# A change to a kernel

A Trainium2 kernel in Tile. Each change is traced through the code before it is run; then its result is given, and at the end why.

## The inputs

From the reference program:

~~~python
kernel_name = 'mk_gnn_preln_d4_gnn_r8_9f9e7b'
~~~

The reference program's inputs, by name, type and shape:

~~~text
x: float32 [512, 512]
src: int32 [16384]
dst: int32 [16384]
L0_gnn_Wq: float32 [512, 512]
L0_gnn_bq: float32 [512]
L0_gnn_Wk: float32 [512, 512]
L0_gnn_bk: float32 [512]
L0_gnn_Wv: float32 [512, 512]
L0_gnn_bv: float32 [512]
L0_gnn_Wo: float32 [512, 512]
L0_gnn_bo: float32 [512]
L0_gnn_W1: float32 [512, 1024]
L0_gnn_b1: float32 [1024]
L0_gnn_W2: float32 [1024, 512]
L0_gnn_b2: float32 [512]
L0_gnn_g1: float32 [512]
L0_gnn_be1: float32 [512]
L0_gnn_g2: float32 [512]
L0_gnn_be2: float32 [512]
L1_gnn_wc: float32 [512, 512]
L1_gnn_wn: float32 [512, 512]
L1_gnn_bias: float32 [512]
L2_gnn_gate_W: float32 [512, 4]
L2_gnn_gate_b: float32 [4]
L2_gnn_Wl: float32 [4, 2, 512, 512]
L2_gnn_bl: float32 [4, 2, 512]
L2_gnn_Wr: float32 [4, 2, 512, 512]
L3_gnn_W: float32 [512, 512]
L3_gnn_b: float32 [512]
~~~

## The kernel

This version passes the check below. Parts that the changes do not touch are left out, as marked.

~~~python
from contextlib import ExitStack
import concourse.bass as bass
import concourse.tile as tile
from concourse import mybir
from concourse.masks import make_identity
from concourse._compat import with_exitstack
F32 = mybir.dt.float32
F16 = mybir.dt.float16
BF16 = mybir.dt.bfloat16
R = mybir.dt.float32r
I32 = mybir.dt.int32
AF = mybir.ActivationFunctionType
ALU = mybir.AluOpType
AX = mybir.AxisListType
PSUM = bass.MemoryType.PSUM
P = 128
N = 512
D = 512
E = 16384
NB = N // P
KB = D // P
H = 8
HD = D // H
FF = 2 * D
FB = FF // P
NX = 4
NCH = E // P
# ... lines 28 to 33 stand in the diff
    x, src, dst, Wq, bq, Wk, bk, Wv, bv, Wo, bo, W1, b1, W2, b2, g1, be1, g2, be2,
    wc, wn, bias1, gate_W, gate_b, Wl, bl, Wr, W3, b3, out,
):
    nc = tc.nc
    const = ctx.enter_context(tc.tile_pool(name="const", bufs=1))
    wpool = ctx.enter_context(tc.tile_pool(name="wpool", bufs=5))
    bcp = ctx.enter_context(tc.tile_pool(name="bcp", bufs=6))
    small = ctx.enter_context(tc.tile_pool(name="small", bufs=4))
    rows = ctx.enter_context(tc.tile_pool(name="rows", bufs=2))
    ps_mm = tc.alloc_tile_pool(name="ps_mm", bufs=2, space=PSUM)
    ps_lo = tc.alloc_tile_pool(name="ps_lo", bufs=2, space=PSUM)
    ps_sc = tc.alloc_tile_pool(name="ps_sc", bufs=1, space=PSUM)
    banks = [(ps_mm, "mm"), (ps_mm, "mm"), (ps_lo, "lo")]
    taken = [0]
    def bank(name):
        pool, tag = banks[taken[0] % len(banks)]
        taken[0] += 1
        return pool.tile([P, 512], F32, tag=tag, name=name)
    nc.scalar.preload_act_table_set("natural_log_exp_and_others")
    sd_i = const.tile([P, 2, NCH], I32, name="sd_i")
    xs = const.tile([P, NB, D], F32, name="xs")
# ... lines 55 to 59 left out
    BQ, BK, B1, BL, G1, BE1 = 0, 4, 8, 16, 32, 36
    def load_vecs():
        at = 0
# ... lines 63 to 72 left out
        t = bcp.tile([P, 512], F32, tag="bc", name=name)
# ... lines 74 to 76 left out
    wq = load_w(Wq, "wq", nc.scalar)
# ... lines 78 to 88 left out
    g1_b, be1_b = load_bc(g1, "g1_b"), load_bc(be1, "be1_b")
    w1 = [load_w(W1[:, i * 512:(i + 1) * 512], f"w1_{i}") for i in range(2)]
    w2 = [load_w(W2[i * 512:(i + 1) * 512, :], f"w2_{i}") for i in range(2)]
    b2_b, g2_b, be2_b = load_bc(b2, "b2_b"), load_bc(g2, "g2_b"), load_bc(be2, "be2_b")
    ones = const.tile([P, 1], F32, name="ones")
    nc.vector.memset(ones, 1.0)
    iota_h = const.tile([P, M], F16, name="iota_h")
    iota8 = const.tile([P, P, 8], F16, name="iota8")
    with tc.tile_pool(name="iotap", bufs=1) as iotap:
        iota8_i = iotap.tile([P, P, 8], I32, name="iota8_i")
        nc.gpsimd.iota(iota8_i, pattern=[[1, P], [0, 8]], base=0, channel_multiplier=0)
        nc.vector.tensor_copy(iota8, iota8_i)
        iota_i = iotap.tile([P, M], I32, name="iota_i")
        nc.gpsimd.iota(iota_i, pattern=[[1, M]], base=0, channel_multiplier=0)
# ... lines 103 to 105 left out
    minus_r = const.tile([P, P], R, name="minus_r")
    nc.vector.tensor_scalar(minus_r, ident, -1.0, None, op0=ALU.mult)
    ones_f = const.tile([P, P], F32, name="ones_f")
    nc.vector.memset(ones_f, 1.0)
    ones_r = const.tile([P, P], R, name="ones_r")
    nc.vector.tensor_copy(ones_r, ones_f)
    tri_i = const.tile([P, NX, NX], I32, name="tri_i")
    nc.gpsimd.iota(tri_i, pattern=[[1, NX], [-1, NX]], base=0, channel_multiplier=0)
    tri = const.tile([P, NX, NX], F32, name="tri")
    nc.vector.tensor_scalar(tri, tri_i, 0.0, None, op0=ALU.is_gt)
    h = const.tile([P, NB, D], F32, name="h")
    hT = const.tile([P, KB, N], F32, name="hT")
# ... lines 118 to 123 left out
    def rsqrt_end(ve, r0, n, name):
# ... lines 125 to 127 left out
        nc.vector.tensor_scalar(t, t, -0.5, 1.5, op0=ALU.mult, op1=ALU.add)
        rs = small.tile([P, n], F32, tag=f"rs{n}", name=f"rs_{name}")
        nc.vector.tensor_mul(rs, t, r0)
        return rs
    def stats_begin(some, name):
        n = len(some)
        mv = small.tile([P, n, 2], F32, tag=f"mv{n}", name=f"mv_{name}")
        for i, row in enumerate(some):
            st = small.tile([P, 6], F32, tag="st", name=f"st_{name}_{i}")
            nc.vector.bn_stats(st, row)
            nc.vector.bn_aggr(mv[:, i, :], st)
        ve = small.tile([P, n], F32, tag=f"ve{n}", name=f"ve_{name}")
        nc.vector.tensor_scalar(ve, mv[:, :, 1], EPS, None, op0=ALU.add)
        return mv, rsqrt_begin(ve, n, name)
    def stats_end(begun):
        return begun[0], rsqrt_end(*begun[1])
    def stats(some, name):
        return stats_end(stats_begin(some, name))
    def norm_relu_begin(blocks, name):
        mv, begun = stats_begin([xs[:, b, :] for b in blocks], f"{name}{blocks[0]}")
        ts = []
        for i, b in enumerate(blocks):
            t = rows.tile([P, D], F32, tag="r0", name=f"nr_{name}{b}")
            nc.vector.tensor_scalar(t, xs[:, b, :], mv[:, i, 0:1], 0.0, op0=ALU.subtract, op1=ALU.max)
            ts.append(t)
        return ts, begun
    def norm_relu_end(blocks, name, begun, first=None):
        rs = rsqrt_end(*begun[1])
        for i, b in enumerate(blocks):
            nc.scalar.activation(h[:, b, :], begun[0][i], AF.Copy, scale=rs[:, i:i + 1])
            if first is not None:
                nc.scalar.activation(first, begun[0][i], AF.Copy, scale=rs[:, i:i + 1])
    def norm_relu(blocks, name, first=None):
        norm_relu_end(blocks, name, norm_relu_begin(blocks, name), first)
    def turn(dst_t, src_t, b, name):
        p = bank(f"tp_{name}{b}")
        for k in range(KB):
            nc.tensor.transpose(p[:, k * P:(k + 1) * P], src_t[:, b, k * P:(k + 1) * P], ident)
        nc.scalar.copy(dst_t[:, :, b * P:(b + 1) * P], p.rearrange("p (k n) -> p k n", k=KB))
    def mm(p, pairs):
        for i, (a, c) in enumerate(pairs):
            nc.tensor.matmul(p, a, c, start=(i == 0), stop=(i == len(pairs) - 1))
    def blk(t, k, j):
        return t[:, k, j * P:(j + 1) * P]
    vecs = const.tile([P, 40], F32, name="vecs")
    ffp = tc.alloc_tile_pool(name="ffp", bufs=1)
    att = tc.alloc_tile_pool(name="att", bufs=1)
# ... lines 175 to 182 stand in the diff
    C = deg_p.tile([P, NB, N], R, name="C")
    ideg_b = deg_p.tile([P, N], F32, name="ideg_b")
    cnt = deg_p.tile([P, NB], F32, name="cnt")
    ct_p = tc.alloc_tile_pool(name="ct_p", bufs=1, side="right")
    CT = ct_p.tile([P, NB, N], R, name="CT")
    W = N // 2
    LEFT, RIGHT = slice(0, W), slice(W, N)
    def first_norm(blocks, begun):
        mv, rs = stats_end(begun)
        nb = small.tile([P, 2], F32, tag="nb", name=f"nb{blocks[0]}")
        nc.vector.scalar_tensor_tensor(nb, mv[:, :, 0], -1.0, rs, op0=ALU.mult, op1=ALU.mult)
        for i, b in enumerate(blocks):
            nc.scalar.activation(h[:, b, :], xs[:, b, :], AF.Relu, bias=nb[:, i:i + 1], scale=rs[:, i:i + 1])
    def project_mm(w, off, j, cols):
        p = bank(f"pqk{off}_{j}_{cols.start}")[:, :W]
        mm(p, [(blk(w, k, j), hT[:, k, cols]) for k in range(KB)])
        return p
    def project_out(p, t, off, j, cols):
        nc.scalar.activation(t[:, j, cols], p, AF.Identity, bias=vecs[:, off + j:off + j + 1])
    def project(w, t, off, j, cols):
        project_out(project_mm(w, off, j, cols), t, off, j, cols)
    AHEAD = 12
    cps = ps_lo.tile([P, M], F32, tag="lo", name="cps")
# ... lines 206 to 208 left out
    def row_act(c):
        if c < NCH and c % 16 in (5, 10, 15):
            dist = ohp.tile([P, M], F16, tag="dist", bufs=2, name=f"dist{c}")
            nc.scalar.activation(dist, iota_h, AF.Abs, bias=nsrc[:, c:c + 1])
            by_act[c] = ohp.tile([P, M], BF16, tag="oha", bufs=5, name=f"oha{c}")
            nc.scalar.activation(by_act[c], dist, AF.Relu, bias=dw_f[:, c:c + 1], scale=ndw[:, c:c + 1])
    def count(c):
        if c % 8 == 0:
            ohd[0] = ohp.tile([P, P, 8], F16, tag="ohd", bufs=3, name=f"ohd{c}")
            nc.vector.tensor_tensor(ohd[0], iota8, dlow_h[:, None, c:c + 8].to_broadcast([P, P, 8]), op=ALU.is_equal)
        if c in by_act:
            ohs = by_act.pop(c)
        else:
            ohs = ohp.tile([P, M], BF16, tag="ohs", name=f"ohs{c}")
            nc.vector.tensor_scalar(ohs, iota_h, src_f[:, c:c + 1], dw_f[:, c:c + 1],
                                    op0=ALU.is_equal, op1=ALU.mult)
        nc.tensor.matmul(cps, ohd[0][:, :, c % 8], ohs, start=(c == 0), stop=(c == NCH - 1))
    def turn_vecs():
        pv = bank("pv")
        nc.tensor.transpose(pv[:, :40], vec_r, ident[:40, :40])
        nc.scalar.copy(vecs, pv[:, :40])
# ... lines 230 to 236 stand in the diff
        for j in range(KB):
            for g in range(2):
                o = g * HD
# ... lines 240 to 255 stand in the diff
        for g in (slice(0, 4), slice(4, 8)):
# ... lines 257 to 285 stand in the diff
        if b == 0:
            aps[hf] = [ps_lo.tile([P, 2, W], F32, tag="lo", name=f"aps{hf}_{k}") for k in range(2)]
        for j in range(KB):
# ... lines 289 to 302 stand in the diff
            nc.tensor.matmul(p, blk(hT, k, b), wv[:, k, :], start=(k == 0), stop=(k == KB - 1))
# ... lines 304 to 313 stand in the diff
        for k in range(2):
            nc.scalar.copy(qT[:, 2 * k:2 * k + 2, hf * W:(hf + 1) * W], aps[hf][k])
    def wo_mm(b, p, ks):
        for k in ks:
            nc.tensor.matmul(p, blk(qT, k, b), wo[:, k, :], start=(k == 0), stop=(k == KB - 1))
    def residual(p, b, name):
        y = rows.tile([P, D], F32, tag="r0", name=f"{name}{b}")
        nc.vector.tensor_add(y, p, h[:, b, :])
        return y
    def count_turn(b):
        p = bank(f"pc{b}")
        for j in range(NB):
            nc.tensor.transpose(p[:, j * P:(j + 1) * P], blk(CT, j, b).bitcast(F32), ident)
        return lambda: nc.scalar.activation(C[:, b, :], p, AF.Copy, accum_out=cnt[:, b:b + 1])
    def norm1(b, y, mv, rs, i=0):
        nc.vector.tensor_scalar(h[:, b, :], y, mv[:, i, 0:1], rs[:, i:i + 1], op0=ALU.subtract, op1=ALU.mult)
    def turn1(hf):
        ps = [bank(f"tp_h1_{hf}_{i}").rearrange("p (k n) -> p k n", k=2) for i in range(2)]
        for i in range(2):
            for k in range(KB):
                nc.tensor.transpose(ps[k // 2][:, k % 2, i * P:(i + 1) * P], h[:, 2 * hf + i, k * P:(k + 1) * P], ident)
        for k in range(KB):
            nc.scalar.activation(hT[:, k, hf * W:(hf + 1) * W], ps[k // 2][:, k % 2, :], AF.Identity,
                                 bias=vecs[:, BE1 + k:BE1 + k + 1], scale=vecs[:, G1 + k:G1 + k + 1])
    def affine1(b):
        nc.vector.tensor_mul(h[:, b, :], h[:, b, :], g1_b)
        nc.vector.tensor_add(h[:, b, :], h[:, b, :], be1_b)
    ffT = {}
    def ff_up_mm(hf, f):
        if f == 0:
            ffT[hf] = ffp.tile([P, FB, W], F32, tag="ffT", name=f"ffT{hf}")
        p = bank(f"pff{hf}_{f}").rearrange("p (i n) -> p i n", i=2)
        for i in range(2):
            mm(p[:, i, :], [(blk(w1[f // 4], k, (f + i) % 4), hT[:, k, hf * W:(hf + 1) * W]) for k in range(KB)])
        return p
    def ff_up_out(hf, f, p):
        for i in range(2):
            nc.scalar.activation(ffT[hf][:, f + i, :], p[:, i, :], AF.Relu,
                                 bias=vecs[:, B1 + f + i:B1 + f + i + 1])
    def ff_up(hf, f):
        ff_up_out(hf, f, ff_up_mm(hf, f))
    def ff_down(b, p, fs):
        c = (b % 2) * P
        for f in fs:
            nc.tensor.matmul(p, ffT[b // 2][:, f, c:c + P], w2[f // 4][:, f % 4, :], start=(f == 0), stop=(f == FB - 1))
    def norm2_a(b, y):
        mv, begun = stats_begin([y], f"l2_{b}")
        t = rows.tile([P, D], F32, tag="r1", name=f"t2_{b}")
        nc.vector.scalar_tensor_tensor(t, y, mv[:, 0, 0:1], g2_b, op0=ALU.subtract, op1=ALU.mult)
        return t, begun
    def norm2_b(b, t, begun):
        rs = rsqrt_end(*begun)
        nc.vector.scalar_tensor_tensor(xs[:, b, :], t, rs, xs[:, b, :], op0=ALU.mult, op1=ALU.add)
        return norm_relu_begin((b,), "n1_")
    def norm2_c(b, begun):
        norm_relu_end((b,), "n1_", begun)
    def add_be2(b):
# ... lines 371 to 377 stand in the diff
                nc.vector.tensor_scalar(di[:, g, :], vi, at, (1 << DIGIT) - 1,
                                        op0=ALU.logical_shift_right, op1=ALU.bitwise_and)
            else:
                nc.vector.tensor_scalar(di[:, g, :], vi, at, None, op0=ALU.logical_shift_right)
                nc.vector.tensor_reduce(top, di[:, g, :], axis=AX.X, op=ALU.max)
# ... lines 383 to 389 stand in the diff
        nc.vector.tensor_reduce(most, sq, axis=AX.X, op=ALU.max)
        nc.vector.tensor_scalar(deg[:, NB + 1:NB + 2], most, 2.0 ** 34, float(4 * E), op0=ALU.is_ge, op1=ALU.mult)
    def check_mm():
        pall = bank("pall")
        nc.tensor.matmul(pall[:1, :NB + 2], ones, deg, start=True, stop=True)
        return pall
    def check_out(pall):
        total = const.tile([1, 1], F32, name="total")
        nc.vector.tensor_reduce(total, pall[:1, :NB + 2], axis=AX.X, op=ALU.add)
        nc.vector.tensor_scalar(flag, total, float(E), None, op0=ALU.not_equal)
    ET = mybir.EngineType
    with tc.manual_schedule(engines={ET.PE, ET.DVE, ET.Activation}):
        pk = {}
        first = [(wk, kT, BK, j, LEFT) if i == 0 else (wq, qT, BQ, j, LEFT) for j in range(KB) for i in range(2)]
        first += [(wk, kT, BK, j, RIGHT) for j in range(2)]
        slow_i = const.tile([P, NCH], I32, name="slow_i")
        nc.vector.tensor_scalar(slow_i, sd_i[:, 0, :], M - 1, None, op0=ALU.bitwise_and)
        src_f = const.tile([P, NCH], F32, name="src_f")
        nc.vector.tensor_copy(src_f, slow_i)
        dlow_i = const.tile([P, NCH], I32, name="dlow_i")
# ... lines 410 to 412 left out
        shi = const.tile([P, NCH], I32, name="shi")
        nc.vector.tensor_scalar(shi, sd_i[:, 0, :], 8, None, op0=ALU.logical_shift_right)
        dw_i = const.tile([P, NCH], I32, name="dw_i")
        nc.vector.tensor_scalar(dw_i, sd_i[:, 1, :], 7, None, op0=ALU.logical_shift_right)
        nc.vector.scalar_tensor_tensor(dw_i, dw_i, 2.0, shi, op0=ALU.mult, op1=ALU.add)
        nc.vector.tensor_scalar(dw_i, dw_i, float(DIGIT), 127.0, op0=ALU.mult, op1=ALU.add)
# ... lines 419 to 421 left out
        nc.vector.tensor_scalar(nsrc, src_f, -1.0, None, op0=ALU.mult)
        ndw = const.tile([P, NCH], F32, name="ndw")
        nc.vector.tensor_scalar(ndw, dw_f, -1.0, None, op0=ALU.mult)
        for c in range(NCH):
# ... lines 426 to 439 left out
            if c in (27, 30):
                turn(hT, h, 2 + (c - 27) // 3, "h0_")
            i, at = divmod(c - 17, 9)
            if 0 <= i < len(first):
                w, t, off, j, cols = first[i]
                if at == 0:
                    pk[i] = project_mm(w, off, j, cols)
                elif at == 5:
                    project_out(pk[i], t, off, j, cols)
            if c == NCH - 8:
                scores(0)
            if c >= 3:
                row_act(c + AHEAD)
            count(c)
        ohp.release()
        soft = tc.alloc_tile_pool(name="soft", bufs=2, reuse_waits="tile")
        vi = soft.tile([P, M], I32, tag="vi", bufs=1, name="vi")
# ... lines 457 to 627 stand in the diff
            begun.append((y, stats_begin([y], f"l1_{2 + i}")))
        for i in range(2):
            y, st = begun[i]
            mv, rs = stats_end(st)
# ... lines 632 to 651 stand in the diff
        ideg = const.tile([P, NB], F32, name="ideg")
        icnt = const.tile([P, NB], F32, name="icnt")
        nanf = const.tile([P, NB], F32, name="nanf")
        nc.vector.tensor_scalar(ideg, deg[:, :NB], 1.0, None, op0=ALU.max)
        nc.vector.reciprocal(ideg, ideg)
        isd1 = const.tile([P, NB], F32, name="isd1")
        nc.vector.tensor_scalar(isd1, deg[:, :NB], 1.0, None, op0=ALU.add)
        rs4 = rsqrt_end(*rsqrt_begin(isd1, NB, "isd"))
        isd = const.tile([P, NB], F32, name="isd")
        nc.vector.tensor_copy(isd, rs4)
        nc.vector.tensor_scalar(icnt, cnt, 1.0, None, op0=ALU.max)
        nc.vector.reciprocal(icnt, icnt)
        nc.vector.reciprocal(nanf, cnt)
        nc.vector.tensor_scalar(nanf, nanf, 0.0, None, op0=ALU.mult)
        ff_up(1, 4)
        ff_up(1, 6)
        banks[:] = [(ps_mm, "mm")]
        turn(hT, h, 0, "h2_")
        turn(hT, h, 1, "h2_")
        banks[:] = [(ps_x, "x")]
        p2, p3 = bank("pf22"), bank("pf23")
        ff_down(2, p2, range(FB))
        y = residual(p2, 2, "y2")
        n1 = norm2_b(2, *norm2_a(2, y))
        norm2_c(2, n1)
        ff_down(3, p3, range(FB))
        y23 = residual(p3, 3, "y2")
    soft.release()
    att.release()
    ps_x.release()
    ps_lo.release()
    ps_mm.release()
    ps = tc.alloc_tile_pool(name="ps", bufs=8, space=PSUM, reuse_waits="tile")
    banks[:] = [(ps, "ps")]
    ffp.release()
    def split_hi(hi, lo, full):
        nc.scalar.copy(hi, full)
# ... lines 689 to 695 left out
    def quarter(t, a, b):
        return t[:, 2 * a:2 * a + 2, W * b:W * (b + 1)]
# ... lines 698 to 723 left out
    def product(p, i, some, fresh=False):
        for m in range(2):
            for l, r in some:
                for k in range(2):
                    nc.tensor.matmul(p[:, m, :], l[i][:, k, m * P:(m + 1) * P], r[i][:, k, :], start=fresh,
                                     stop=(k == 1), skip_group_check=True)
                    fresh = False
    def plus(x, p, y=None):
        t = uu.tile([P, 2, W], F32, tag="u", name="u_sum") if y is None else y
        nc.vector.tensor_add(t, p, x)
        return t
    def seven(name, terms, first, result):
        pa, pb, pc = (halves(f"{name}_{i}") for i in "abc")
# ... lines 737 to 750 left out
    def sums_tile(name):
        return ws.tile([P, 3, 2, W], F32, tag="ws", name=f"ws_{name}")
    def weights0(e):
        l = []
        for nm, src_w in (("wr0", Wr), ("wl0", Wl)):
            w = load_w(src_w[e, 0], f"{nm}_{e}")
            l.append(left_sums(w, sums_tile(f"{nm}_{e}")))
# ... lines 758 to 760 left out
    pair = main.tile([P, 2, NB, D], F32, tag="pair", name="pair")
    beta = pair.bitcast(R)
    hs = main.tile([P, 2, NB, D], R, tag="hs", name="hs")
    def beta_quarter(i, j, value):
        return split_hi(*(beta[:, g, 2 * i:2 * i + 2, j * W:(j + 1) * W] for g in range(2)), value)
    def add_bias1(b):
        nc.vector.tensor_add(xs[:, b, :], xs[:, b, :], bias1_b)
    def alpha_mm(b):
        p = bank(f"pal{b}")
        mm(p, [(blk(hT, k, b), wcs[:, k, :]) for k in range(KB)])
        return lambda: nc.vector.tensor_add(xs[:, b, :], p, xs[:, b, :])
    def gamma_mm(b, p=None, some=range(NB)):
        p = bank(f"psu{b}") if p is None else p
        for j in some:
            for i in range(2):
                nc.tensor.matmul(p, blk(CT, j, b), beta[:, i, j, :], start=(j == 0 and i == 0),
                                 stop=(j == NB - 1 and i == 1))
        return lambda: nc.vector.scalar_tensor_tensor(xs[:, b, :], p, icnt[:, b:b + 1], xs[:, b, :],
                                                      op0=ALU.mult, op1=ALU.add)
# ... lines 780 to 785 left out
    def turn_pe(b):
# ... lines 787 to 789 left out
        return lambda: nc.scalar.copy(hT[:, :, b * P:(b + 1) * P], p.rearrange("p (k n) -> p k n", k=KB))
    def gates_mm(b):
        mm(pg[:, b * NX:(b + 1) * NX], [(blk(hT, k, b), gw[:, k, :]) for k in range(KB)])
    def around_mm(b):
        for k in range(KB):
            for i in range(2):
                nc.tensor.matmul(pag[k], blk(hs[:, i, :, :], b, k), C[:, b, :], start=(b == 0 and i == 0),
                                 stop=(b == NB - 1 and i == 1))
    with tc.manual_schedule(engines={ET.PE, ET.DVE, ET.Activation}):
        RB, rb = right_steps(wns, sums_tile("wns"))
        ub, last = (uu.tile([P, 2, W], F32, tag="u", name=n) for n in ("u_first", "u_last"))
# ... lines 801 to 807 left out
        nc.scalar.copy(ub, ba)
        a3 = norm2_a(3, y23)
        al = [alpha_mm(0)]
        turn(hT, h, 2, "h2_")
        n3 = norm2_b(3, *a3)
        al.append(alpha_mm(1))
        norm2_c(3, n3)
# ... lines 815 to 832 left out
        al.append(alpha_mm(2))
# ... lines 834 to 848 left out
        al.append(alpha_mm(3))
# ... lines 850 to 859 left out
        psu.append(gamma_mm(3, p3, (0, 1)))
# ... lines 861 to 895 left out
        spair = main.tile([P, 2, NB, D], F32, tag="pair", name="sums")
        sums = spair.rearrange("p g s (k n) -> p g s k n", k=2)
        agT = main.tile([P, KB, N], F32, tag="agT", name="agT")
        XR = [right_sums(hT, sums[:, 0, 0:3], sums[:, 0, 3])]
        for k in range(KB):
            nc.vector.tensor_mul(agT[:, k, :], pag[k], ideg_b)
        XR.append(right_sums(agT, sums[:, 1, 0:3], sums[:, 1, 3]))
# ... lines 903 to 905 left out
    def copied(p):
        t = uu.tile([P, 2, W], F32, tag="u", name="u_first")
        nc.scalar.copy(t, p)
# ... lines 909 to 917 left out
    def hidden(e, ws0):
        eT = two.tile([P, KB, N], F32, tag="eT", name=f"eT{e}")
        def result(i, j, value):
            v = value(None)
            for m in range(2):
                o = BL + e * KB + 2 * i + m
                nc.scalar.activation(eT[:, 2 * i + m, j * W:(j + 1) * W], v[:, m, :], AF.Relu, bias=vecs[:, o:o + 1])
        seven(f"pe{e}", [(ws0[0], XR[0]), (ws0[1], XR[1])], copied, result)
        eTs[e] = eT
    def gates():
        lg = main.tile([P, NB, NX], F32, name="lg")
        nc.vector.tensor_add(lg, pg[:, :NB * NX].rearrange("p (b e) -> p b e", e=NX),
                             gb[:, None, :].to_broadcast([P, NB, NX]))
        rank = main.tile([P, NB, NX], F32, name="rank")
        for b in range(NB):
            lj = lg[:, b, None, :].to_broadcast([P, NX, NX])
            li = lg[:, b, :, None].to_broadcast([P, NX, NX])
            ra = small.tile([P, NX, NX], F32, tag="ra", name=f"ra{b}")
            rb = small.tile([P, NX, NX], F32, tag="rb", name=f"rb{b}")
            nc.vector.tensor_tensor(ra, lj, li, op=ALU.is_gt)
            nc.vector.tensor_tensor(rb, lj, li, op=ALU.is_equal)
            nc.vector.tensor_mul(rb, rb, tri)
            nc.vector.tensor_add(ra, ra, rb)
            nc.vector.tensor_reduce(rank[:, b, :], ra, axis=AX.X, op=ALU.add)
# ... lines 942 to 944 left out
        nc.vector.tensor_sub(gt, lg, g4[:, :, None].to_broadcast([P, NB, NX]))
        nc.scalar.activation(gt, gt, AF.Exp)
        z4 = main.tile([P, NB], F32, name="z4")
        nc.vector.tensor_reduce(z4, gt, axis=AX.X, op=ALU.add)
        nc.vector.reciprocal(z4, z4)
        nc.vector.tensor_mul(gt, gt, z4[:, :, None].to_broadcast([P, NB, NX]))
        nc.vector.scalar_tensor_tensor(gt, rank, 2.0, gt, op0=ALU.is_lt, op1=ALU.mult)
        return gt
    def close(e, b, t, zz, gt):
        q = bank(f"pq{e}_{b}")
        mm(q, [(blk(C, a, b), zz[:, i, a, :]) for a in range(NB) for i in range(2)])
        nc.vector.scalar_tensor_tensor(t, q, ideg[:, b:b + 1], t, op0=ALU.mult, op1=ALU.add)
        r = rows.tile([P, D], F32, tag="r1", name=f"re{e}_{b}")
# ... lines 958 to 960 left out
    def outer(e, w, gt):
# ... lines 962 to 964 left out
        zz = main.tile([P, 2, NB, D], R, tag="hs", name=f"zz{e}")
        def result_z(i, j, value):
            v = value(None)
            hi, lo = (zz[:, g, 2 * i:2 * i + 2, j * W:(j + 1) * W] for g in range(2))
            split(hi, lo, v)
        seven(f"pz{e}", [(L, wl)], copied, result_z)
        te = te_p.tile([P, NB, D], F32, tag="te", name=f"te{e}")
        if e < NX - 1:
            bias = [bl_b[:, None, j * W:(j + 1) * W].to_broadcast([P, 2, W]) for j in range(2)]
            def first_o(p):
                ts = []
                for j in range(2):
                    t = uu.tile([P, 2, W], F32, tag="u", name=f"u_b{e}_{j}")
                    nc.vector.tensor_add(t, p, bias[j])
                    ts.append(t)
                return ts
            def result_o(i, j, value):
                t = te[:, 2 * i:2 * i + 2, j * W:(j + 1) * W]
# ... lines 983 to 987 left out
        for b in range(NB):
            if e == NX - 1:
                p = bank(f"po{e}_{b}")
                mm(p, [(blk(eT, k, b), wr[:, k, :]) for k in range(KB)])
# ... lines 992 to 999 left out
    def weighted(b, w3, b3_b, gs):
        p = bank(f"ph{b}")
        mm(p, [(blk(hT, k, b), w3[:, k, :]) for k in range(KB)])
        t = rows.tile([P, D], F32, tag="r0", name=f"th{b}")
        nc.vector.tensor_add(t, p, b3_b)
        gg = rows.tile([P, D], F32, tag="r1", name=f"gg{b}")
# ... lines 1006 to 1008 left out
    def sums_of(p, b, some, gs):
        for c in some:
            for i in range(2):
                nc.tensor.matmul(p, blk(C, c, b), gs[:, i, c, :], start=(c == 0 and i == 0),
                                 stop=(c == NB - 1 and i == 1))
    def out_of(p, b, parts):
        r = rows.tile([P, D], F32, tag="r1", name=f"rm{b}")
        o = uu.tile([P, 2, W], F32, tag="u", name=f"o{b}").rearrange("p m n -> p (m n)")
        n = D // parts
# ... lines 1018 to 1023 left out
    with tc.manual_schedule(engines={ET.PE}):
# ... lines 1025 to 1028 left out
        a2 = weights0(2)
        outer(0, o0, gt)
        o1 = weights1(1)
        hidden(2, a2)
# ... lines 1033 to 1041 left out
        gs = main.tile([P, 2, NB, D], R, tag="hs", name="gs")
        for b in range(NB):
            nc.vector.tensor_add(blk(C, b, b), blk(C, b, b).bitcast(F32), ident)
            nc.vector.tensor_scalar(xs[:, b, :], xs[:, b, :], nanf[:, b:b + 1], None, op0=ALU.add)
# ... lines 1046 to 1066 left out
):
    nc = tc.nc
    const = ctx.enter_context(tc.tile_pool(name="const", bufs=1))
    wpool = ctx.enter_context(tc.tile_pool(name="wpool", bufs=5))
    bcp = ctx.enter_context(tc.tile_pool(name="bcp", bufs=6))
    ohp = ctx.enter_context(tc.tile_pool(name="ohp", bufs=8))
    small = ctx.enter_context(tc.tile_pool(name="small", bufs=4))
    rows = ctx.enter_context(tc.tile_pool(name="rows", bufs=3))
    ps_acc = ctx.enter_context(tc.tile_pool(name="ps_acc", bufs=4, space=PSUM))
    ps = ctx.enter_context(tc.tile_pool(name="ps", bufs=4, space=PSUM))
    def bank(name):
        return ps.tile([P, 512], F32, tag="ps", name=name)
    sd_i = const.tile([P, 2, NCH], I32, name="sd_i")
    nc.sync.dma_start(sd_i[:, 0, :], src.rearrange("(p c) -> p c", p=P))
    nc.sync.dma_start(sd_i[:, 1, :], dst.rearrange("(p c) -> p c", p=P))
    xs = const.tile([P, NB, D], F32, name="xs")
# ... lines 1083 to 1085 left out
    at = 0
# ... lines 1087 to 1091 left out
    BQ, BK, B1, BL = 0, 4, 8, 16
# ... lines 1093 to 1097 left out
        t = bcp.tile([P, 512], F32, tag="bc", name=name)
        nc.sync.dma_start(t, bass.AP(tensor=v.tensor, offset=v.offset, ap=[[0, P], [1, 512]]))
        return t
    wq = load_w(Wq, "wq")
# ... lines 1102 to 1114 left out
    iota_i = const.tile([P, N], I32, name="iota_i")
    nc.gpsimd.iota(iota_i, pattern=[[1, N]], base=0, channel_multiplier=0)
    iota_h = const.tile([P, N], F16, name="iota_h")
    nc.vector.tensor_copy(iota_h, iota_i)
    tri_i = const.tile([P, NX, NX], I32, name="tri_i")
    nc.gpsimd.iota(tri_i, pattern=[[1, NX], [-1, NX]], base=0, channel_multiplier=0)
    tri = const.tile([P, NX, NX], F32, name="tri")
    nc.vector.tensor_scalar(tri, tri_i, 0.0, None, op0=ALU.is_gt)
    sd_f = const.tile([P, 2, NCH], F32, name="sd_f")
    nc.vector.tensor_copy(sd_f, sd_i)
    h = const.tile([P, NB, D], F32, name="h")
    hT = const.tile([P, KB, N], F32, name="hT")
    def stats(row, name):
        st = small.tile([P, 6], F32, tag="st", name=f"st_{name}")
        nc.vector.bn_stats(st, row)
        mv = small.tile([P, 2], F32, tag="mv", name=f"mv_{name}")
        nc.vector.bn_aggr(mv, st)
        ve = small.tile([P, 1], F32, tag="ve", name=f"ve_{name}")
        nc.vector.tensor_scalar(ve, mv[:, 1:2], EPS, None, op0=ALU.add)
        sq = small.tile([P, 1], F32, tag="sq", name=f"sq_{name}")
        nc.scalar.activation(sq, ve, AF.Sqrt)
        rs = small.tile([P, 1], F32, tag="rs", name=f"rs_{name}")
        nc.vector.reciprocal(rs, sq)
        return mv, rs
    def norm_relu(b, name):
        mv, rs = stats(xs[:, b, :], f"{name}{b}")
        t = rows.tile([P, D], F32, tag="r0", name=f"nr_{name}{b}")
        nc.vector.tensor_scalar(t, xs[:, b, :], mv[:, 0:1], 0.0, op0=ALU.subtract, op1=ALU.max)
        nc.scalar.activation(h[:, b, :], t, AF.Copy, scale=rs)
    def turn(dst_t, src_t, b, name):
# ... lines 1145 to 1147 left out
        nc.scalar.copy(dst_t[:, :, b * P:(b + 1) * P], p.rearrange("p (k n) -> p k n", k=KB))
    def mm(p, pairs):
        for i, (a, c) in enumerate(pairs):
            nc.tensor.matmul(p, a, c, start=(i == 0), stop=(i == len(pairs) - 1))
    def blk(t, k, j):
        return t[:, k, j * P:(j + 1) * P]
    vecs = const.tile([P, 32], F32, name="vecs")
    pv = bank("pv")
    nc.tensor.transpose(pv[:, :32], vec_r, ident[:32, :32])
    nc.scalar.copy(vecs, pv[:, :32])
    cps = [ps_acc.tile([P, 512], F32, tag="acc", name=f"cps{j}") for j in range(NB)]
    for c in range(NCH):
        ohs = ohp.tile([P, N], F16, tag="ohs", name=f"ohs{c}")
        nc.vector.tensor_scalar(ohs, iota_h, sd_f[:, 0, c:c + 1], None, op0=ALU.is_equal)
        ohd = ohp.tile([P, N], F16, tag="ohd", name=f"ohd{c}")
        nc.vector.tensor_scalar(ohd, iota_h, sd_f[:, 1, c:c + 1], None, op0=ALU.is_equal)
# ... lines 1164 to 1168 left out
    CT = const.tile([P, NB, N], F32, name="CT")
    mask = const.tile([P, NB, N], F16, name="mask")
    deg = const.tile([P, NB], F32, name="deg")
    for j in range(NB):
        nc.scalar.activation(CT[:, j, :], cps[j], AF.Copy, accum_out=deg[:, j:j + 1])
        nc.vector.tensor_scalar(mask[:, j, :], CT[:, j, :], 0.0, None, op0=ALU.is_gt)
    def layer0():
        with tc.tile_pool(name="att", bufs=1) as att, tc.tile_pool(name="att2", bufs=2) as att2:
            qT = att.tile([P, KB, N], F32, name="qT")
            kT = att.tile([P, KB, N], F32, name="kT")
            v = att.tile([P, NB, D], F32, name="v")
            aoT = att.tile([P, KB, N], F32, name="aoT")
            for w, t, off in ((wq, qT, BQ), (wk, kT, BK)):
                for j in range(KB):
                    p = bank(f"pqk{off}_{j}")
                    mm(p, [(blk(w, k, j), hT[:, k, :]) for k in range(KB)])
                    nc.scalar.activation(t[:, j, :], p, AF.Identity, bias=vecs[:, off + j:off + j + 1])
            for b in range(NB):
                p = bank(f"pv{b}")
                mm(p, [(blk(hT, k, b), wv[:, k, :]) for k in range(KB)])
                nc.vector.tensor_add(v[:, b, :], p, bv_b)
            aps = [ps_acc.tile([P, 512], F32, tag="acc", name=f"aps{j}") for j in range(KB)]
            def av(b, s):
                for hh in range(H):
                    o = (hh % 2) * HD
                    nc.tensor.matmul(aps[hh // 2][o:o + HD, :], v[:, b, hh * HD:(hh + 1) * HD], s[:, hh, :],
                                     start=(b == 0), stop=(b == NB - 1), skip_group_check=True)
            before = None
            for b in range(NB):
                s = att2.tile([P, H, N], F32, name=f"s{b}", tag="s")
                for hh in range(H):
                    o, j = (hh % 2) * HD, hh // 2
                    p = bank(f"psc{b}_{hh}")
                    nc.tensor.matmul(p, kT[o:o + HD, j, b * P:(b + 1) * P], qT[o:o + HD, j, :], start=True, stop=True)
                    nc.vector.scalar_tensor_tensor(s[:, hh, :], p, 1.0 / 8.0, mask[:, b, :],
                                                   op0=ALU.mult, op1=ALU.mult)
                m = att.tile([P, 4, N], F32, name=f"m{b}", tag="tree")
# ... lines 1206 to 1208 left out
                nc.gpsimd.tensor_sub(s, s, m[:, 0:1, :].to_broadcast([P, H, N]))
                nc.scalar.activation(s, s, AF.Exp)
                z = att.tile([P, 4, N], F32, name=f"z{b}", tag="tree")
# ... lines 1212 to 1215 left out
                nc.vector.tensor_mul(s, s, z[:, 1:2, :].to_broadcast([P, H, N]))
# ... lines 1217 to 1220 left out
            for j in range(KB):
                nc.scalar.copy(aoT[:, j, :], aps[j])
            g1_b, be1_b = load_bc(g1, "g1_b"), load_bc(be1, "be1_b")
            for b in range(NB):
                nc.gpsimd.tensor_add(h[:, b, :], h[:, b, :], bo_b)
            for b in range(NB):
                p = bank(f"pwo{b}")
                mm(p, [(blk(aoT, k, b), wo[:, k, :]) for k in range(KB)])
                y = rows.tile([P, D], F32, tag="r0", name=f"y{b}")
                nc.vector.tensor_add(y, p, h[:, b, :])
                mv, rs = stats(y, f"l1_{b}")
                t = rows.tile([P, D], F32, tag="r1", name=f"t{b}")
# ... lines 1233 to 1269 left out
    b2_b, g2_b, be2_b = load_bc(b2, "b2_b"), load_bc(g2, "g2_b"), load_bc(be2, "be2_b")
# ... lines 1271 to 1282 left out
    for b in range(NB):
# ... lines 1284 to 1287 left out
        mv, rs = stats(y, f"l2_{b}")
        t = rows.tile([P, D], F32, tag="r1", name=f"t2{b}")
# ... lines 1290 to 1372 left out
            r = rows.tile([P, D], F32, tag="r1", name=f"re{e}_{b}")
# ... lines 1374 to 1391 left out
        r = rows.tile([P, D], F32, tag="r1", name=f"rm{b}")
# ... lines 1393 to 1409 left out
def kernel(**inputs):
# ... lines 1411 to 1417 left out
    for name in _INS:
        a = _np.ascontiguousarray(inputs[name])
        arrays[f"in_{name}_dram"] = a
        args.append(nc.dram_tensor(f"in_{name}_dram", a.shape, _mybir.dt.from_np(a.dtype), kind="ExternalInput").ap())
    for i, (shape, dtype) in enumerate(_OUTS):
        dt = _mybir.dt.from_np(_np.dtype(dtype))
        args.append(nc.dram_tensor(f"out_{i}_dram", shape, dt, kind="ExternalOutput").ap())
# ... lines 1425 to 1429 left out
~~~

## The check

Each version is built for the chip and then run in the instruction-level simulator with its race detector on. The run must end, and the outputs must be finite and agree with the reference within bounds. A version can fail by a data race, a semaphore race, a deadlock, NaN or inf, wrong values, a read of memory that it has not written, or a refusal by the build. The simulator fills memory that was never written with NaN and refuses most reads of bytes that still belong to an earlier tile. Tile gives a tile its slot at its first write; tiles of one tag take their slots in the order in which the code first writes them, while other ready work may be reordered; a deadlock over slots is found when the kernel is built.

## Change 1, to the kernel above

~~~diff
--- before.py
+++ after.py
@@ -28,6 +28,8 @@
 EPS = 1e-5
 DIGIT = 3
 M = N // 2
+FAR = 2.0 ** 13
+LEAST = 2.0 ** -64
 @with_exitstack
 def fast(
     ctx: ExitStack, tc: tile.TileContext, flag,
@@ -175,8 +177,7 @@
     qT = att.tile([P, KB, N], F32, name="qT")
     kT = att.tile([P, KB, N], F32, name="kT")
     v = att.tile([P, NB, D], F32, name="v")
-    vs = att.tile([P, 2, NB, D], R, name="vs")
-    none8 = att.tile([P, NB, N], R, name="none8")
+    none = att.tile([P, NB, N], F32, name="none")
     deg = const.tile([P, NB + 2], F32, name="deg")
     sq = const.tile([P, 2 * NB], F32, name="sq")
     deg_p = ctx.enter_context(tc.tile_pool(name="deg_p", bufs=1, side="right", reuse_waits="tile"))
@@ -230,7 +231,7 @@
     def place(i):
         hf, b = divmod(i, NB)
         return hf, b, slice(hf * W, (hf + 1) * W)
-    psc, sm, rz, aps = {}, {}, {}, {}
+    psc, sm, far, rz, aps = {}, {}, {}, {}, {}
     def scores(i):
         hf, b, cols = place(i)
         psc[i] = ps_sc.tile([P, H, W], F32, tag="sc", name=f"psc{i}")
@@ -240,16 +241,20 @@
                 nc.tensor.matmul(psc[i][:, 4 * g + j, :], kT[o:o + HD, j, b * P:(b + 1) * P], qT[o:o + HD, j, cols],
                                  start=(j % 2 == 0), stop=True, skip_group_check=True)
     def maximum(i):
+        hf, b, cols = place(i)
         if i == 0:
-            m = rows.tile([P, D], R, tag="r1", name="m0")[:, :W]
+            m = rows.tile([P, D], F32, tag="r1", name="m0")[:, :W]
         else:
-            m = soft.tile([P, W], R, tag="m", bufs=1, name=f"m{i}")
+            m = soft.tile([P, W], F32, tag="m", name=f"m{i}")
         nc.vector.tensor_reduce(m, psc[i].rearrange("p h n -> p n h"), axis=AX.X, op=ALU.max)
         sm[i] = (soft.tile([P, H, W], F32, tag="s", bufs=3, name=f"s{i}"), m)
+    def maximum_far(i):
+        hf, b, cols = place(i)
+        far[i] = soft.tile([P, W], R, tag="mr", name=f"mr{i}")
+        nc.vector.tensor_add(far[i], sm[i][1], none[:, b, cols])
     def minus_max(i):
-        _, m = sm[i]
         for g in range(H // 2):
-            nc.tensor.matmul(psc[i][:, 2 * g:2 * g + 2, :], minus_r, m[:, None, :].to_broadcast([P, 2, W]),
+            nc.tensor.matmul(psc[i][:, 2 * g:2 * g + 2, :], minus_r, far[i][:, None, :].to_broadcast([P, 2, W]),
                              start=False, stop=True, skip_group_check=True)
     def exponent(i):
         s, m = sm[i]
@@ -257,29 +262,26 @@
             nc.scalar.activation(s[:, g, :], psc[i][:, g, :], AF.Exp, scale=1.0 / 8.0)
     def squares(i):
         _, m = sm[i]
-        nc.scalar.activation(m, m.bitcast(F32), AF.Square, accum_out=sq[:, i:i + 1])
+        nc.scalar.activation(m, m, AF.Square, accum_out=sq[:, i:i + 1])
     def total(i):
         s, _ = sm[i]
         za = soft.tile([P, 4, W], F32, tag="za", bufs=1, name=f"za{i}")
         nc.vector.tensor_add(za, s[:, 0:4, :], s[:, 4:8, :])
         nc.vector.tensor_add(za[:, 0:2, :], za[:, 0:2, :], za[:, 2:4, :])
         z = za[:, 2, :]
-        nc.vector.tensor_add(z, za[:, 0, :], za[:, 1, :])
+        nc.vector.scalar_tensor_tensor(z, za[:, 0, :], H * LEAST, za[:, 1, :], op0=ALU.max, op1=ALU.add)
         r = soft.tile([P, 1, W], F32, tag="r", name=f"r{i}")
         nc.scalar.activation(r[:, 0, :], z, AF.Ln)
         nc.scalar.activation(r[:, 0, :], r[:, 0, :], AF.Exp, scale=-1.0)
         rz[i] = (z, r)
     def weight(i):
-        hf, b, cols = place(i)
         z, r = rz[i]
         nc.vector.scalar_tensor_tensor(z, z, -1.0, r[:, 0, :], op0=ALU.mult, op1=ALU.mult)
         nc.vector.scalar_tensor_tensor(r[:, 0, :], z, 2.0, r[:, 0, :], op0=ALU.add, op1=ALU.mult)
-        nc.vector.scalar_tensor_tensor(r[:, 0, :], CT[:, b, cols].bitcast(F32), 0.0, r[:, 0, :],
-                                       op0=ALU.is_gt, op1=ALU.mult)
         rz[i] = r
     def spread(i):
         s, _ = sm[i]
-        nc.vector.tensor_mul(s, s, rz[i].to_broadcast([P, H, W]))
+        nc.vector.scalar_tensor_tensor(s, s, LEAST, rz[i].to_broadcast([P, H, W]), op0=ALU.max, op1=ALU.mult)
     def gather(i):
         hf, b, cols = place(i)
         s, _ = sm[i]
@@ -289,14 +291,8 @@
             for g in range(2):
                 o = g * HD
                 nc.tensor.matmul(aps[hf][j // 2][o:o + HD, j % 2, :], v[:, b, (2 * j + g) * HD:(2 * j + g + 1) * HD],
-                                 s[:, 4 * g + j, :], start=(b == 0 and j % 2 == 0), stop=False,
+                                 s[:, 4 * g + j, :], start=(b == 0 and j % 2 == 0), stop=(b == NB - 1),
                                  skip_group_check=True)
-    def gather_none(i):
-        hf, b, cols = place(i)
-        for k in range(2):
-            for j in range(KB):
-                nc.tensor.matmul(aps[hf][j // 2][:, j % 2, :], blk(vs[:, k, :, :], b, j), none8[:, b, cols],
-                                 start=False, stop=(b == NB - 1 and k == 1), skip_group_check=True)
     def v_mm(b, p=None, ks=range(KB)):
         p = bank(f"pv{b}") if p is None else p
         for k in ks:
@@ -304,10 +300,6 @@
         return p
     def v_add(b, p):
         nc.vector.tensor_add(v[:, b, :], p, bv_b)
-    def v_high(b):
-        nc.scalar.copy(vs[:, 0, b, :], v[:, b, :])
-    def v_low(b):
-        nc.vector.tensor_sub(vs[:, 1, b, :], v[:, b, :], vs[:, 0, b, :].bitcast(F32))
     def add_bo(b):
         nc.vector.tensor_add(h[:, b, :], h[:, b, :], bo_b)
     def heads_out(hf):
@@ -371,7 +363,7 @@
         nc.vector.tensor_add(xs[:, b, :], xs[:, b, :], be2_b)
     top = const.tile([P, 1], F32, name="top")
     def digits(b):
-        di = soft.tile([P, 2, M], I32, tag="di", bufs=2, name=f"di{b}")
+        di = soft.tile([P, 2, M], I32, tag="di", bufs=4, name=f"di{b}")
         for g in range(2):
             at = DIGIT * (2 * b + g)
             if 2 * b + g < 2 * NB - 1:
@@ -383,7 +375,7 @@
                 nc.vector.tensor_scalar(deg[:, NB:NB + 1], top, float(1 << DIGIT), float(4 * E),
                                         op0=ALU.is_ge, op1=ALU.mult)
         di = di.rearrange("p g n -> p (g n)")
-        nc.vector.tensor_scalar(none8[:, b, :], di, 0.0, 1.0 / H, op0=ALU.is_equal, op1=ALU.mult)
+        nc.vector.tensor_scalar(none[:, b, :], di, 0.0, FAR, op0=ALU.is_equal, op1=ALU.mult)
         return lambda: nc.scalar.activation(CT[:, b, :], di, AF.Copy, accum_out=deg[:, b:b + 1])
     def score_check():
         most = const.tile([P, 1], F32, name="most")
@@ -457,171 +449,161 @@
         banks[:] = [(ps_mm, "mm")]
         maximum(0)
         pk = [project_mm(wk, BK, j, RIGHT) for j in (3, 2)]
-        minus_max(0)
-        project_out(pk[0], kT, BK, 3, RIGHT)
         nc.vector.tensor_copy(vi, cps)
         d = [digits(0)]
+        maximum_far(0)
+        minus_max(0)
+        squares(0)
+        project_out(pk[0], kT, BK, 3, RIGHT)
+        d.append(digits(1))
         d[0]()
         exponent(0)
         project_out(pk[1], kT, BK, 2, RIGHT)
-        squares(0)
-        d.append(digits(1))
-        d[1]()
-        d.append(digits(2))
-        d[2]()
+        d += [digits(2), digits(3)]
         pv = [v_mm(0)]
         scores(1)
+        add_bo(1)
+        for b in (1, 2, 3):
+            d[b]()
         total(0)
-        d.append(digits(3))
-        d[3]()
         v_add(0, pv[0])
-        v_high(0)
+        add_bo(0)
         pv.append(v_mm(1))
+        weight(0)
         maximum(1)
+        maximum_far(1)
         minus_max(1)
+        squares(1)
         exponent(1)
-        squares(1)
-        weight(0)
+        spread(0)
         v_add(1, pv[1])
-        spread(0)
+        p = project_mm(wq, BQ, 2, RIGHT)
+        project_out(p, qT, BQ, 2, RIGHT)
+        scores(2)
+        gather(0)
+        total(1)
+        p = project_mm(wq, BQ, 3, RIGHT)
+        maximum(2)
+        maximum_far(2)
+        minus_max(2)
+        squares(2)
+        project_out(p, qT, BQ, 3, RIGHT)
+        exponent(2)
+        weight(1)
+        spread(1)
         p = project_mm(wq, BQ, 0, RIGHT)
         project_out(p, qT, BQ, 0, RIGHT)
-        scores(2)
-        v_low(0)
-        gather(0)
-        total(1)
-        maximum(2)
-        p = project_mm(wq, BQ, 2, RIGHT)
-        minus_max(2)
-        gather_none(0)
-        exponent(2)
-        squares(2)
-        weight(1)
-        spread(1)
-        project_out(p, qT, BQ, 2, RIGHT)
-        v_high(1)
         scores(3)
+        total(2)
+        p = project_mm(wq, BQ, 1, RIGHT)
+        project_out(p, qT, BQ, 1, RIGHT)
         gather(1)
-        total(2)
         maximum(3)
-        p = project_mm(wq, BQ, 3, RIGHT)
-        project_out(p, qT, BQ, 3, RIGHT)
+        maximum_far(3)
         minus_max(3)
+        squares(3)
         exponent(3)
-        squares(3)
-        v_low(1)
         weight(2)
         spread(2)
-        p = project_mm(wq, BQ, 1, RIGHT)
-        project_out(p, qT, BQ, 1, RIGHT)
-        gather_none(1)
         pv.append(v_mm(2))
+        scores(4)
         total(3)
-        add_bo(0)
-        add_bo(1)
-        scores(4)
         v_add(2, pv[2])
-        v_high(2)
+        add_bo(3)
+        gather(2)
         weight(3)
-        gather(2)
+        pv.append(v_mm(3))
         maximum(4)
-        p = v_mm(3, None, (0, 1))
+        maximum_far(4)
         minus_max(4)
+        squares(4)
         exponent(4)
-        squares(4)
-        v_mm(3, p, (2, 3))
-        v_low(2)
         spread(3)
-        ct = [count_turn(0)]
-        v_add(3, p)
-        v_high(3)
+        v_add(3, pv[3])
+        add_bo(2)
+        gather(3)
+        heads_out(0)
         scores(5)
-        gather_none(2)
-        gather(3)
         total(4)
-        v_low(3)
-        ct[0]()
-        ct.append(count_turn(1))
-        gather_none(3)
-        heads_out(0)
-        maximum(5)
-        weight(4)
-        minus_max(5)
-        exponent(5)
-        ct[1]()
-        squares(5)
-        spread(4)
-        add_bo(2)
-        add_bo(3)
         pw = [bank("pwo0"), bank("pwo1")]
         wo_mm(0, pw[0], range(KB))
-        scores(6)
-        wo_mm(1, pw[1], range(KB))
-        total(5)
+        maximum(5)
+        maximum_far(5)
+        minus_max(5)
+        squares(5)
+        exponent(5)
+        weight(4)
         ys = [residual(pw[0], 0, "y")]
         st = [stats_begin(ys[:1], "l1_0")]
-        maximum(6)
-        weight(5)
-        ct.append(count_turn(2))
-        minus_max(6)
-        exponent(6)
+        wo_mm(1, pw[1], range(KB))
+        spread(4)
+        rs = [stats_end(st[0])]
         ys.append(residual(pw[1], 1, "y"))
         st.append(stats_begin(ys[1:], "l1_1"))
-        ct[2]()
+        scores(6)
+        gather(4)
+        maximum(6)
+        maximum_far(6)
+        ct = [count_turn(0), count_turn(1)]
+        minus_max(6)
+        rs.append(stats_end(st[1]))
+        for b in range(2):
+            norm1(b, ys[b], *rs[b])
+        exponent(6)
+        turn1(0)
+        scores(7)
+        total(5)
+        ct[0]()
+        ct[1]()
         squares(6)
-        gather(4)
-        gather_none(4)
-        for b in range(2):
-            norm1(b, ys[b], *stats_end(st[b]))
-        scores(7)
-        turn1(0)
-        spread(5)
         total(6)
         p = ff_up_mm(0, 0)
         maximum(7)
+        maximum_far(7)
+        squares(7)
+        ff_up_out(0, 0, p)
+        p = ff_up_mm(0, 2)
         minus_max(7)
-        ff_up_out(0, 0, p)
+        exponent(7)
+        ff_up_out(0, 2, p)
+        weight(5)
+        spread(5)
         gather(5)
-        gather_none(5)
-        weight(6)
-        exponent(7)
-        squares(7)
-        p = ff_up_mm(0, 2)
-        spread(6)
         ps_sc.release()
         ps_x = tc.alloc_tile_pool(name="ps_x", bufs=4, space=PSUM, reuse_waits="tile")
         banks[:] = [(ps_x, "x")]
+        weight(6)
+        spread(6)
+        p = ff_up_mm(0, 4)
         total(7)
+        ff_up_out(0, 4, p)
         gather(6)
-        ff_up_out(0, 2, p)
-        gather_none(6)
-        p = ff_up_mm(0, 4)
-        ct.append(count_turn(3))
-        ct[3]()
         weight(7)
         spread(7)
+        ff_up(0, 6)
         gather(7)
-        gather_none(7)
-        ff_up_out(0, 4, p)
         heads_out(1)
-        ff_up(0, 6)
+        nc.vector.tensor_add(be1_b, be1_b, b2_b)
         score_check()
+        for b in range(2):
+            affine1(b)
+        for b in range(NB):
+            add_be2(b)
+        p0 = bank("pf20")
+        ff_down(0, p0, range(FB))
+        banks[:] = [(ps_mm, "mm")]
         pall = check_mm()
+        banks[:] = [(ps_x, "x")]
         check_out(pall)
-        nc.vector.tensor_add(be1_b, be1_b, b2_b)
-        p0 = bank("pf20")
-        ff_down(0, p0, range(1))
         pw = [bank("pwo2"), bank("pwo3")]
         wo_mm(2, pw[0], range(KB))
         wo_mm(3, pw[1], range(KB))
-        pdeg = bank("pdeg")
-        mm(pdeg, [(ones_r, C[:, b, :]) for b in range(NB)])
-        ff_down(0, p0, range(1, FB))
-        nc.vector.tensor_scalar(ideg_b, pdeg, 1.0, None, op0=ALU.max)
-        affine1(0)
-        affine1(1)
-        for b in range(NB):
-            add_be2(b)
+        y0 = residual(p0, 0, "y2")
+        a2 = norm2_a(0, y0)
+        n1 = norm2_b(0, *a2)
+        norm2_c(0, n1)
+        p1 = bank("pf21")
+        ff_down(1, p1, range(FB))
         begun = []
         for i in range(2):
             y = residual(pw[i], 2 + i, "y")
@@ -632,20 +614,21 @@
             norm1(2 + i, y, mv, rs)
         banks[:] = [(ps_mm, "mm")]
         turn1(1)
-        y = residual(p0, 0, "y2")
-        a2 = norm2_a(0, y)
+        for b in (2, 3):
+            count_turn(b)()
         banks[:] = [(ps_x, "x")]
-        p1 = bank("pf21")
-        ff_down(1, p1, range(FB))
-        n1 = norm2_b(0, *a2)
-        norm2_c(0, n1)
-        p = ff_up_mm(1, 0)
         y = residual(p1, 1, "y2")
         a2 = norm2_a(1, y)
+        p = ff_up_mm(1, 0)
         ff_up_out(1, 0, p)
         n1 = norm2_b(1, *a2)
         ff_up(1, 2)
         norm2_c(1, n1)
+        banks[:] = [(ps_mm, "mm")]
+        pdeg = bank("pdeg")
+        mm(pdeg, [(ones_r, C[:, b, :]) for b in range(NB)])
+        nc.vector.tensor_scalar(ideg_b, pdeg, 1.0, None, op0=ALU.max)
+        banks[:] = [(ps_x, "x")]
         for b in (2, 3):
             affine1(b)
         nc.vector.reciprocal(ideg_b, ideg_b)
~~~

### Trace

1. The hunks in order.
 - Constants `FAR = 2**13` and `LEAST = 2**-64` are added.
 - Pool `att`: `vs` (2·4·512·4 = 16384 B) and `none8` (8192 B) go; `none` F32 (8192 B) comes.
 - `maximum`: m becomes F32; tag "m" loses `bufs=1` and takes the pool's 2.
 - `maximum_far`: new R tile, tag "mr", 2 bufs, m + none. `minus_max` multiplies `far[i]`.
 - `squares` drops the bitcast.
 - `total`: z = max(za0, H·LEAST) + za1. `weight` loses its CT mask. `spread` becomes max(s, LEAST)·r.
 - `gather` takes `stop=(b == NB - 1)`; `gather_none`, `v_high` and `v_low` go.
 - `digits`: "di" bufs 2 to 4; it writes `none`, 0 or 8192.
 - The schedule of PE, DVE and Activation is rewritten; `pdeg` moves late and to ps_mm.

2. Space. `att` shrinks by 16384 B. In `soft`, W = 256: "m" grows by 1024 B, "mr" adds 2048 B, and "di" grows by 2·2·256·4 = 4096 B. The growth is 7168 B, in another pool. `att` is allocated before `ohp.release()` and `soft` after it, on what looks like the same side, so the net is a fall of 9216 B. The space closes.

3. Masking mathematics. Before, edges with CT = 0 got weight 0 and `none8`·v added 1/8 per head. Now a pair with no edge has m + 8192 subtracted from every head: exp((s − m − 8192)/8), with 8192/8 = 1024, underflows to 0. Then `max(s, LEAST)` gives 2^-64 for all 8 heads. z: za0 and za1 are 0, so z = max(0, 8·2^-64) + 0 = 2^-61. r = 1/z = 2^61 and s = 2^-64·2^61 = 1/8. This equals the uniform softmax over heads.

4. Is Ln then Exp accurate at 2^-61? ln = −42.28, and Exp with scale −1 gives about 2^61 with a relative error of perhaps 1e-5. `weight` computes z = −z·r, then (z + 2)·r, a Newton step, which squares the error. Values reach 2^61, below fp32's limit. Finite.

5. For a pair with an edge, one head of the maximum has exp ≈ 1. If it lies in za1, za0 may be tiny; the max with 2^-61 adds nothing visible. z is at least about 1. `max(s, LEAST)` lifts tiny weights to 2^-64, negligible.

6. Rounding of `far`. It is fp32r, and m + 8192 may lose low bits, about 1e-3 in fp32 and more if R is narrower. For pairs with no edge that shifts an exponent of −1024, harmless. For edges none = 0, so m is rounded as R just as the old m was. Does the sign of s − m matter if m is rounded? The error is common to the eight heads and cancels in the normalisation, as z uses the same s.

7. The score check uses `squares` on m: it now squares the unrounded m, not far, and overwrites m in place with accum into `sq[:, i]`. m for i = 0 is in `rows` tag "r1", and its last reader is `maximum_far(0)`, ahead of `squares(0)` in the schedule. For i = 1..7 `maximum_far` is likewise placed before `squares`. All eight calls appear: 0, 1, 2, 3, 4, 5, 6 (after `ct[1]()`) and 7. `sq` is complete before `score_check`.

8. Who writes `none` before `maximum_far(i)`? `digits(0)` precedes `maximum_far(0)`. `digits(1)`, then `digits(2)` and `digits(3)`, stand before `maximum_far(1)`. i = 4..7 reuse b = 0..3. `digits(b)` writes `none[:, b, :]` over N = 512: di is two groups of 256, so 512 columns match. Mixed I32 input with op0 is_equal has the same form as before; the output goes from R to F32.

9. "di" slots: four tiles with 4 bufs, so no waiting. The lambdas d[0]..d[3] each run once and write CT and deg; with CT's readers (`count_turn`, `gamma_mm`) all later. `top` is written when 2b+g = 7, in `digits(3)`.

10. Tag "s" has bufs=3: s3 needs s0's readers done, `gather(0)`. It is allocated in `maximum(3)` but first written in `exponent(3)`, after `gather(1)`. s4 needs `gather(1)`: earlier than `exponent(4)`. s5 at `exponent(5)` needs gather(2): done. s6 at `exponent(6)` needs gather(3): done before `heads_out(0)`. s7 at `exponent(7)` needs gather(4): placed after `scores(6)`, earlier. No cycle.

11. Tag "m", 2 bufs, tiles m1..m7: m3 waits for `squares(1)`. m6 waits for `squares(4)`; m7 for `squares(5)`. All earlier. Tag "mr": mr2 waits for `minus_max(0)`; mr7 for `minus_max(5)`. Earlier.

12. Tag "za", bufs=1: the za tile is held by `total(i)` until `weight(i)` has read z. Is every `weight(i)` placed before `total(i+1)`? `total(0)`, `weight(0)`, then `total(1)`: yes. `total(1)`, `weight(1)`, `total(2)`: yes. `total(2)`, `weight(2)`, `total(3)`: yes. `total(3)`, `weight(3)`, `total(4)`: yes. `total(4)`, `weight(4)` before `ys`, then `total(5)` after `scores(7)`: yes. Then `total(5)` is followed by `ct[0]()`, `ct[1]()`, `squares(6)`, `total(6)`, with `weight(5)` only after `ff_up_out(0, 2, p)`. Is za6 blocked? za6's first write on DVE, `tensor_add(za, ...)`, needs za5 freed; za5's last reader is `weight(5)`, whose DVE instruction reads and writes z = za[:, 2, :] later in the same DVE queue. DVE is in `manual_schedule(engines={PE, DVE, Activation})`, so the code order stands on DVE.

13. Does the old code avoid that? There `total(5)` came before `weight(5)`, then `total(6)` after `spread(5)`; `weight(6)` precedes `total(7)`. Each weight preceded the next total. In the new code `total(6)` precedes `weight(5)`, and `weight(6)` precedes `total(7)`. So only this pair is out of order. The allocation reads `tag="za", bufs=1`, and no hunk alters it: the hunk shows it as context. `rz[5] = (z, r)` holds the za5 view until `weight(5)`.

14. Could za6 escape? A tile takes its slot at its first write, and za6's first write is `tensor_add(za, s6...)` on DVE ahead of `weight(5)`. The release of za5 depends on all its accessors, including `weight(5)`. `reuse_waits="tile"` on `soft` sets how reuse waits are made; it does not add a slot. DVE keeps the written order here, so it would wait at za6 for an instruction behind it. The build finds such a cycle over slots.

15. The remaining places. PSUM: `psc` has one buffer; `scores(7)` follows `exponent(6)`. `ps_sc` release follows `exponent(7)`. `ct[0]`/`ct[1]` banks: at this point banks is ps_mm with 2 slots; `count_turn(0)`, `(1)` take both, then `turn1(0)` asks for two further banks before `ct[0]()` and `ct[1]()` read the first two.

16. Follow that. `banks[:] = [(ps_mm, "mm")]` was set at the head and is not altered until ps_x. `turn1(0)` makes PE transposes into two new "mm" tiles, needing pc0 and pc1 freed. Their readers, `ct[0]()` and `ct[1]()`, are Activation copies placed after `turn1(0)`'s own Activation work, which reads the new tiles. Activation order: turn1's activations, then ct[0], ct[1]. PE waits for ct[0]; ct[0] waits behind turn1's activations, which wait for PE. This is a second cycle, unless an omitted line changes `banks`; the printed hunk covers this stretch whole.

17. Two separate cycles, in code order "mm" first and "za" second, both certain on every schedule since PE, DVE and Activation keep written order. Arithmetic, space and coverage of `none` close. The forecast is a deadlock over slots, found at the build.

Verdict before the run: it deadlocks (chance of passing: 4 in 100).

### Result

The version deadlocked.

~~~text
DeadlockException: Deadlock detected!
Tile wcs_1710 (needed by I-1711, InstDMACopy from kernel.py::72) is waiting for a slot of tag 'w' of pool 'wpool' (bufs=5); all of that tag's slots are held by w1_0_122, w1_1_124, w2_0_126, w2_1_128, wo_114.
Tile bl_b0_2235 (needed by I-2236, InstDMACopy from kernel.py::76) is waiting for a slot of tag 'bc' of pool 'bcp' (bufs=6); all of that tag's slots are held by b2_b_130, be1_b_120, be2_b_134, bias1_b_1714, g1_b_118, g2_b_132.
Tile tp_h1_0_0_1205 (needed by I-1207, InstMatmult from kernel.py::326) is waiting for a slot of tag 'mm' of pool 'ps_mm' (bufs=2); all of that tag's slots are held by pc0_1181, pc1_1186.
Tile za6_1238 (needed by I-1239, InstTensorTensor from kernel.py::269) is waiting for a slot of tag 'za' of pool 'soft' (bufs=1); all of that tag's slots are held by za5_1228.
If the tiles on a line above must be live at the same time, raise bufs= for their tag or give some of them another tag.
  line 1408, in kernel: with _tile.TileContext(nc) as tc:
~~~

## Trying a fix

Steps 16 and 12 to 14 found both cycles. The message's `tp_h1_0_0_1205` waits for tag `mm` (bufs=2), held by `pc0_1181` and `pc1_1186`; `za6_1238` waits for tag `za` (bufs=1), held by `za5_1228`. The `wpool` and `bcp` lines name later loads stuck behind them.

~~~diff
--- before.py
+++ after.py
@@ -551,10 +551,11 @@
             norm1(b, ys[b], *rs[b])
         exponent(6)
+        ct[0]()
+        ct[1]()
         turn1(0)
         scores(7)
         total(5)
-        ct[0]()
-        ct[1]()
         squares(6)
+        weight(5)
         total(6)
         p = ff_up_mm(0, 0)
@@ -567,5 +568,4 @@
         exponent(7)
         ff_up_out(0, 2, p)
-        weight(5)
         spread(5)
         gather(5)
~~~

Activation now reads `pc0` and `pc1` before `turn1(0)` asks for their banks, and DVE finishes with `za5` before `total(6)` writes `za6`. Tag `r` still closes: `r7` comes after `spread(5)`. No tile, slot or byte is added. Later turns of `mm`, `x`, `s`, `r0` and `ffT` recount without a cycle. The remaining risk is a fault the deadlock hid: a value bound near `2**-61`, or a slot use in left-out lines. Chance of passing: 85 in 100.

The patched version passed the check.

The run confirms that both cycles are gone and that no other fault stops the check; the patched version was not run on a chip. The two moves passed together, so neither alone is proven. The patch cures the fault for the check.

## Why change 1 failed

The rule that decides the case is that a tile takes its slot at its first write and gives it back only after all its accessors. Its first half is in the check's description; the second is Tile's release rule.

In the kernel before the change, `ct[0]()`, `ct[1]()` and `ct[2]()` all preceded `turn1(0)`, and `weight(5)` preceded `total(6)`.

On a chip. The build stops while the instructions are being ordered, so no program exists and nothing reaches a chip.

The trace in hindsight. The forecast was right. Steps 12 to 14 and 15 to 16 decided it. Step 17 named both faults, and the patched version has neither. Step 7 is false in "its last reader is `maximum_far(0)`": `squares(0)` reads m too, through `activation(m, m, AF.Square, ...)`; nothing hangs on it. Step 2 guessed at the allocation side ("looks like the same side") and step 6 at the width of R; the pass of the patched version, which keeps both, shows that they did no harm there. The 'w' and 'bc' waits were not forecast; that they were only downstream fits the pass, since the patch touches neither pool.

To carry over. When a manual schedule is reordered, check for each tag with more tiles than slots that no use of the tile that must give up its slot has to wait for the first write of the tile that needs it, either by standing behind that write on an engine whose order is fixed or through a chain of waits across engines.
